# Bounded number of embedding-row gathers in flight, with the row-buffer completion semaphores split per turn

A Trainium2 kernel in raw Bass, reviewed for correctness before it was run.

## The reference

~~~python
import numpy as np
import jax
import jax.numpy as jnp
def _softmax(x, axis=-1):
    return jax.nn.softmax(x, axis=axis)
def _gelu(x):
    return jax.nn.gelu(x, approximate=True)
def _silu(x):
    return jax.nn.silu(x)
def _sigmoid(x):
    return jax.nn.sigmoid(x)
def _layernorm(x, axis=-1, eps=1e-05):
    m = jnp.mean(x, axis=axis, keepdims=True)
    v = jnp.var(x, axis=axis, keepdims=True)
    return (x - m) / jnp.sqrt(v + eps)
def _scatter_add(tgt, idx, src, axis=0):
    return tgt.at[idx].add(src)
def _segment_sum(src, seg, n):
    return jax.ops.segment_sum(src, seg, n)
kernel_name = 'mk_dlrm_tower_d1_rec_r8_0105bd'
def setup_inputs(seed: int=0):
    np.random.seed(seed)
    _w = jnp.asarray
    def _rec_inputs():
        import jax
        import jax.numpy as jnp
        _tk = jax.random.key(seed)
        dense_ctx = jax.random.normal(jax.random.fold_in(_tk, 190), (2048, 16), jnp.float32)
        ids = jnp.stack([jax.random.randint(jax.random.fold_in(_tk, 200 + f), (2048,), 0, v, jnp.int32) for f, v in enumerate([1000, 1250, 1000, 12500, 1000, 125000, 12500, 1000, 1000, 12500, 12500, 1000, 125000, 1000, 125000, 1250, 125000, 1250, 1000, 1250, 1000, 125000, 125000, 1000, 12500, 125000, 1000, 12500, 1250, 12500, 1250, 1000, 1000, 1000, 1000, 1250, 1000, 1250, 1000, 1250])], axis=1)
        tbl_0 = 0.05 * jax.random.normal(jax.random.fold_in(_tk, 500 + 0), (1000, 32), jnp.float32)
        tbl_1 = 0.05 * jax.random.normal(jax.random.fold_in(_tk, 500 + 1), (1250, 32), jnp.float32)
        tbl_2 = 0.05 * jax.random.normal(jax.random.fold_in(_tk, 500 + 2), (1000, 32), jnp.float32)
        tbl_3 = 0.05 * jax.random.normal(jax.random.fold_in(_tk, 500 + 3), (12500, 32), jnp.float32)
        tbl_4 = 0.05 * jax.random.normal(jax.random.fold_in(_tk, 500 + 4), (1000, 32), jnp.float32)
        tbl_5 = 0.05 * jax.random.normal(jax.random.fold_in(_tk, 500 + 5), (125000, 32), jnp.float32)
        tbl_6 = 0.05 * jax.random.normal(jax.random.fold_in(_tk, 500 + 6), (12500, 32), jnp.float32)
        tbl_7 = 0.05 * jax.random.normal(jax.random.fold_in(_tk, 500 + 7), (1000, 32), jnp.float32)
        tbl_8 = 0.05 * jax.random.normal(jax.random.fold_in(_tk, 500 + 8), (1000, 32), jnp.float32)
        tbl_9 = 0.05 * jax.random.normal(jax.random.fold_in(_tk, 500 + 9), (12500, 32), jnp.float32)
        tbl_10 = 0.05 * jax.random.normal(jax.random.fold_in(_tk, 500 + 10), (12500, 32), jnp.float32)
        tbl_11 = 0.05 * jax.random.normal(jax.random.fold_in(_tk, 500 + 11), (1000, 32), jnp.float32)
        tbl_12 = 0.05 * jax.random.normal(jax.random.fold_in(_tk, 500 + 12), (125000, 32), jnp.float32)
        tbl_13 = 0.05 * jax.random.normal(jax.random.fold_in(_tk, 500 + 13), (1000, 32), jnp.float32)
        tbl_14 = 0.05 * jax.random.normal(jax.random.fold_in(_tk, 500 + 14), (125000, 32), jnp.float32)
        tbl_15 = 0.05 * jax.random.normal(jax.random.fold_in(_tk, 500 + 15), (1250, 32), jnp.float32)
        tbl_16 = 0.05 * jax.random.normal(jax.random.fold_in(_tk, 500 + 16), (125000, 32), jnp.float32)
        tbl_17 = 0.05 * jax.random.normal(jax.random.fold_in(_tk, 500 + 17), (1250, 32), jnp.float32)
        tbl_18 = 0.05 * jax.random.normal(jax.random.fold_in(_tk, 500 + 18), (1000, 32), jnp.float32)
        tbl_19 = 0.05 * jax.random.normal(jax.random.fold_in(_tk, 500 + 19), (1250, 32), jnp.float32)
        tbl_20 = 0.05 * jax.random.normal(jax.random.fold_in(_tk, 500 + 20), (1000, 32), jnp.float32)
        tbl_21 = 0.05 * jax.random.normal(jax.random.fold_in(_tk, 500 + 21), (125000, 32), jnp.float32)
        tbl_22 = 0.05 * jax.random.normal(jax.random.fold_in(_tk, 500 + 22), (125000, 32), jnp.float32)
        tbl_23 = 0.05 * jax.random.normal(jax.random.fold_in(_tk, 500 + 23), (1000, 32), jnp.float32)
        tbl_24 = 0.05 * jax.random.normal(jax.random.fold_in(_tk, 500 + 24), (12500, 32), jnp.float32)
        tbl_25 = 0.05 * jax.random.normal(jax.random.fold_in(_tk, 500 + 25), (125000, 32), jnp.float32)
        tbl_26 = 0.05 * jax.random.normal(jax.random.fold_in(_tk, 500 + 26), (1000, 32), jnp.float32)
        tbl_27 = 0.05 * jax.random.normal(jax.random.fold_in(_tk, 500 + 27), (12500, 32), jnp.float32)
        tbl_28 = 0.05 * jax.random.normal(jax.random.fold_in(_tk, 500 + 28), (1250, 32), jnp.float32)
        tbl_29 = 0.05 * jax.random.normal(jax.random.fold_in(_tk, 500 + 29), (12500, 32), jnp.float32)
        tbl_30 = 0.05 * jax.random.normal(jax.random.fold_in(_tk, 500 + 30), (1250, 32), jnp.float32)
        tbl_31 = 0.05 * jax.random.normal(jax.random.fold_in(_tk, 500 + 31), (1000, 32), jnp.float32)
        tbl_32 = 0.05 * jax.random.normal(jax.random.fold_in(_tk, 500 + 32), (1000, 32), jnp.float32)
        tbl_33 = 0.05 * jax.random.normal(jax.random.fold_in(_tk, 500 + 33), (1000, 32), jnp.float32)
        tbl_34 = 0.05 * jax.random.normal(jax.random.fold_in(_tk, 500 + 34), (1000, 32), jnp.float32)
        tbl_35 = 0.05 * jax.random.normal(jax.random.fold_in(_tk, 500 + 35), (1250, 32), jnp.float32)
        tbl_36 = 0.05 * jax.random.normal(jax.random.fold_in(_tk, 500 + 36), (1000, 32), jnp.float32)
        tbl_37 = 0.05 * jax.random.normal(jax.random.fold_in(_tk, 500 + 37), (1250, 32), jnp.float32)
        tbl_38 = 0.05 * jax.random.normal(jax.random.fold_in(_tk, 500 + 38), (1000, 32), jnp.float32)
        tbl_39 = 0.05 * jax.random.normal(jax.random.fold_in(_tk, 500 + 39), (1250, 32), jnp.float32)
        _rk = jax.random.fold_in(_tk, 7)
        W_top1 = 0.0354441 * jax.random.normal(jax.random.fold_in(_tk, 801), (796, 512), jnp.float32)
        W_top2 = 0.0441942 * jax.random.normal(jax.random.fold_in(_tk, 802), (512, 256), jnp.float32)
        W_top3 = 0.0625 * jax.random.normal(jax.random.fold_in(_tk, 803), (256, 1), jnp.float32)
        b_top1 = jnp.zeros((512,), jnp.float32)
        b_top2 = jnp.zeros((256,), jnp.float32)
        return (dense_ctx, ids, tbl_0, tbl_1, tbl_2, tbl_3, tbl_4, tbl_5, tbl_6, tbl_7, tbl_8, tbl_9, tbl_10, tbl_11, tbl_12, tbl_13, tbl_14, tbl_15, tbl_16, tbl_17, tbl_18, tbl_19, tbl_20, tbl_21, tbl_22, tbl_23, tbl_24, tbl_25, tbl_26, tbl_27, tbl_28, tbl_29, tbl_30, tbl_31, tbl_32, tbl_33, tbl_34, tbl_35, tbl_36, tbl_37, tbl_38, tbl_39, W_top1, b_top1, W_top2, b_top2, W_top3)
    dense_ctx, ids, tbl_0, tbl_1, tbl_2, tbl_3, tbl_4, tbl_5, tbl_6, tbl_7, tbl_8, tbl_9, tbl_10, tbl_11, tbl_12, tbl_13, tbl_14, tbl_15, tbl_16, tbl_17, tbl_18, tbl_19, tbl_20, tbl_21, tbl_22, tbl_23, tbl_24, tbl_25, tbl_26, tbl_27, tbl_28, tbl_29, tbl_30, tbl_31, tbl_32, tbl_33, tbl_34, tbl_35, tbl_36, tbl_37, tbl_38, tbl_39, W_top1, b_top1, W_top2, b_top2, W_top3 = _rec_inputs()
    def _L0_rec_setup():
        import jax, jax.numpy as jnp
        import numpy as np
        NUM_FIELDS = 40
        _I_IDX, _J_IDX = np.triu_indices(NUM_FIELDS, k=1)
        key = jax.random.key(seed)
        k1, k2 = jax.random.split(key)
        batch, num_fields, embed_dim = (1024, NUM_FIELDS, 32)
        num_interactions = num_fields * (num_fields - 1) // 2
        embeddings = jax.random.normal(k1, (batch, num_fields, embed_dim), dtype=jnp.float32)
        W = jax.random.normal(k2, (num_interactions, embed_dim, embed_dim), dtype=jnp.float32)
        return {'embeddings': embeddings, 'W': W}
    _L0_rec_all = _L0_rec_setup()
    _L0_rec_in = {k: v for k, v in _L0_rec_all.items() if k in ('W',)}
    del _L0_rec_all
    return {'dense_ctx': dense_ctx, 'ids': ids, 'tbl_0': tbl_0, 'tbl_1': tbl_1, 'tbl_2': tbl_2, 'tbl_3': tbl_3, 'tbl_4': tbl_4, 'tbl_5': tbl_5, 'tbl_6': tbl_6, 'tbl_7': tbl_7, 'tbl_8': tbl_8, 'tbl_9': tbl_9, 'tbl_10': tbl_10, 'tbl_11': tbl_11, 'tbl_12': tbl_12, 'tbl_13': tbl_13, 'tbl_14': tbl_14, 'tbl_15': tbl_15, 'tbl_16': tbl_16, 'tbl_17': tbl_17, 'tbl_18': tbl_18, 'tbl_19': tbl_19, 'tbl_20': tbl_20, 'tbl_21': tbl_21, 'tbl_22': tbl_22, 'tbl_23': tbl_23, 'tbl_24': tbl_24, 'tbl_25': tbl_25, 'tbl_26': tbl_26, 'tbl_27': tbl_27, 'tbl_28': tbl_28, 'tbl_29': tbl_29, 'tbl_30': tbl_30, 'tbl_31': tbl_31, 'tbl_32': tbl_32, 'tbl_33': tbl_33, 'tbl_34': tbl_34, 'tbl_35': tbl_35, 'tbl_36': tbl_36, 'tbl_37': tbl_37, 'tbl_38': tbl_38, 'tbl_39': tbl_39, 'W_top1': W_top1, 'b_top1': b_top1, 'W_top2': W_top2, 'b_top2': b_top2, 'W_top3': W_top3, 'L0_rec_W': _L0_rec_in['W']}
def reference(dense_ctx, ids, tbl_0, tbl_1, tbl_2, tbl_3, tbl_4, tbl_5, tbl_6, tbl_7, tbl_8, tbl_9, tbl_10, tbl_11, tbl_12, tbl_13, tbl_14, tbl_15, tbl_16, tbl_17, tbl_18, tbl_19, tbl_20, tbl_21, tbl_22, tbl_23, tbl_24, tbl_25, tbl_26, tbl_27, tbl_28, tbl_29, tbl_30, tbl_31, tbl_32, tbl_33, tbl_34, tbl_35, tbl_36, tbl_37, tbl_38, tbl_39, W_top1, b_top1, W_top2, b_top2, W_top3, L0_rec_W):
    import jax
    import jax.numpy as jnp
    def _L0_rec_ref(embeddings, W):
        import jax, jax.numpy as jnp
        import numpy as np
        NUM_FIELDS = 40
        _I_IDX, _J_IDX = np.triu_indices(NUM_FIELDS, k=1)
        vi = embeddings[:, _I_IDX, :]
        vj = embeddings[:, _J_IDX, :]
        return jnp.einsum('bke,kef,bkf->bk', vi, W, vj)
    e = jnp.stack([tbl_0[ids[:, 0]], tbl_1[ids[:, 1]], tbl_2[ids[:, 2]], tbl_3[ids[:, 3]], tbl_4[ids[:, 4]], tbl_5[ids[:, 5]], tbl_6[ids[:, 6]], tbl_7[ids[:, 7]], tbl_8[ids[:, 8]], tbl_9[ids[:, 9]], tbl_10[ids[:, 10]], tbl_11[ids[:, 11]], tbl_12[ids[:, 12]], tbl_13[ids[:, 13]], tbl_14[ids[:, 14]], tbl_15[ids[:, 15]], tbl_16[ids[:, 16]], tbl_17[ids[:, 17]], tbl_18[ids[:, 18]], tbl_19[ids[:, 19]], tbl_20[ids[:, 20]], tbl_21[ids[:, 21]], tbl_22[ids[:, 22]], tbl_23[ids[:, 23]], tbl_24[ids[:, 24]], tbl_25[ids[:, 25]], tbl_26[ids[:, 26]], tbl_27[ids[:, 27]], tbl_28[ids[:, 28]], tbl_29[ids[:, 29]], tbl_30[ids[:, 30]], tbl_31[ids[:, 31]], tbl_32[ids[:, 32]], tbl_33[ids[:, 33]], tbl_34[ids[:, 34]], tbl_35[ids[:, 35]], tbl_36[ids[:, 36]], tbl_37[ids[:, 37]], tbl_38[ids[:, 38]], tbl_39[ids[:, 39]]], axis=1)
    z = _L0_rec_ref(e, L0_rec_W)
    z = z.reshape(z.shape[0], -1)
    h = jnp.concatenate([z, dense_ctx], axis=1)
    h = jnp.maximum(h @ W_top1 + b_top1, 0.0)
    h = jnp.maximum(h @ W_top2 + b_top2, 0.0)
    y = h @ W_top3
    return y
_drawn_inputs = setup_inputs
def setup_inputs(seed=0):
    import zlib
    import numpy as np
    out = dict(_drawn_inputs(seed))
    spreads = {'b_top1': (0.0, 0.1), 'b_top2': (0.0, 0.1)}
    factors = {}
    for name, (base, spread) in spreads.items():
        noise = np.random.default_rng([zlib.crc32(name.encode()), seed]).standard_normal(out[name].shape)
        drawn = base * np.exp(spread * noise) if base else spread * noise
        out[name] = jnp.asarray(drawn.astype(out[name].dtype))
    for name, factor in factors.items():
        out[name] = (out[name] * factor).astype(out[name].dtype)
    return out
~~~

## The kernel before

This version passed the check below.

~~~python
import math
from contextlib import ExitStack
import numpy as np
import concourse.bass as bass
from concourse import mybir
F32 = mybir.dt.float32
BF16 = mybir.dt.bfloat16
I32 = mybir.dt.int32
I16 = mybir.dt.int16
ACT = mybir.ActivationFunctionType
ALU = mybir.AluOpType
PART = 128
BATCH, FIELDS, EMB, DENSE = 2048, 40, 32, 16
HID1, HID2 = 512, 256
CHUNK = 512
CHUNKS = BATCH // CHUNK
Q = PART // EMB
GROUPS = FIELDS // Q
GATHERS = CHUNK // EMB
PAIRS = FIELDS * (FIELDS - 1) // 2
PER_KT = EMB // Q
DENSE_ROW = Q * (PER_KT - 1)
M1, M2 = HID1 // PART, HID2 // PART
MIXES = ((0, 1, 1, 1), (0, 0, 0, 1), (1, 1, 0, 0))
def plan_quads():
    quads = []
    for p in range(GROUPS // 2):
        c, g = 2 * p, 2 * p + 1
        mix = [("mix", p, k) for k in range(len(MIXES))]
        both = [[(0, g, ("group", c)), (1, g, mix[2]), (2, c, mix[1]), (3, c, mix[1])],
                [(0, c, ("group", g)), (1, c, mix[0]), (3, g, ("group", g)), (2, g, mix[2])]]
        of_c = [[(r, c, ("group", other)) for r in range(Q)] for other in range(c)]
        of_g = [[(r, g, ("group", other)) for r in range(Q)] for other in range(c)]
        quads += of_c + of_g[:2] + both + of_g[2:]
    return quads
def fields_of(tile):
    if tile[0] == "group":
        return [tile[1] * Q + q for q in range(Q)]
    return [(2 * tile[1] + side) * Q + q for q, side in enumerate(MIXES[tile[2]])]
def groups_in(tile):
    return {field // Q for field in fields_of(tile)}
QUAD = plan_quads()
QUADS = len(QUAD)
TOTAL = CHUNKS * QUADS
KT = -(-QUADS // PER_KT)
assert QUADS % PER_KT < PER_KT and {frozenset((g * Q + r, f)) for quad in QUAD for r, g, tile in quad for f in fields_of(tile)
                                    if f != g * Q + r} == {frozenset((a, b)) for b in range(FIELDS) for a in range(b)}
def groups_of(n):
    return {g for g in range(GROUPS) for _, moving, tile in QUAD[n] if g == moving or g in groups_in(tile)}
def mixed_of(n):
    return next((tile[1] for _, _, tile in QUAD[n] if tile[0] == "mix"), None)
def first_quad(g):
    return next(n for n in range(QUADS) if g in groups_of(n))
def last_quad(g):
    return [n for n in range(QUADS) if g in groups_of(n)][-1]
MIXED = [[n for n in range(QUADS) if mixed_of(n) == p] for p in range(GROUPS // 2)]
ROW_SLOTS, ET_SLOTS, PROD_SLOTS, IDS_SLOTS = 4, 14, 3, 3
PAIR_BANKS = 3
TRANSPOSE_AHEAD = 1
LOADS = [(0, 3), (3, 10), (10, 21), (21, 36), (36, QUADS)]
LAYERS = [(KT, M1), (M1, M2), (M2, 1)]
MLP_OUTS = M1 + M2 + 1
MLP_STEPS = [(layer_, m_, k_) for layer_, (ins_, outs_) in enumerate(LAYERS)
             for m_ in range(outs_) for k_ in range(ins_)]
def mlp_out(layer, m):
    return sum(outs for _, outs in LAYERS[:layer]) + m
HOT_ROWS = 1000
HOT_FIELDS = [0, 2, 4, 7, 8, 11, 13, 18, 20, 23, 26, 31, 32, 33, 34, 36]
PERM = HOT_FIELDS + [f for f in range(FIELDS) if f not in HOT_FIELDS]
HOT_GROUPS = len(HOT_FIELDS) // Q
HOT_COUNT = (4, 4, 4, 4)
HOTS = [(t, g) for t in range(CHUNKS) for g in range(HOT_COUNT[t])]
GATHERED = [(t, g) for t in range(CHUNKS) for g in range(HOT_COUNT[t], GROUPS)]
UNITS, PARTS_OF = 8, 3
HOT_SLOTS = 4
SPLITS = [(g, part) for g in range(HOT_GROUPS) for part in range(PARTS_OF - 1)]
def batches(t, steps):
    tiles = {}
    for step in steps:
        tiles.setdefault(step[1:4], []).append(step)
    made = []
    for at, tile in enumerate(tiles.values()):
        if t == CHUNKS - 1:
            starts = list(range(0, len(tile) - (at == 0), 2))
        else:
            starts = list(range(0, len(tile) - 1, 2)) if HOT_COUNT[t + 1] < HOT_GROUPS else [0, 4] if at < 2 else [0]
        made += [tile[a:b] for a, b in zip(starts, starts[1:] + [len(tile)])]
    return made
CYCLES = [(0,)] + [(at, at + 1) for at in range(1, TOTAL - 1, 2)] + [(TOTAL - 1,)]
def plan_sides():
    sides = {at: [] for at in range(TOTAL)}
    for h, at in ((2, 0), (3, 2)):
        for u in range(UNITS):
            sides[at + u // HOT_SLOTS].append(("hot", h, u))
    own = HOT_COUNT[0]
    units = [("hot", h, u) for h in range(own, own + HOT_COUNT[1]) for u in range(UNITS)]
    for k, unit in enumerate(units):
        sides[UNITS_FROM + k // 3 * 4 + k % 3].append(unit)
    for t in range(1, CHUNKS):
        steps = batches(t, [("mlp", t - 1) + step for step in MLP_STEPS])
        hots = [h for h, (t_, _) in enumerate(HOTS) if t_ == t + 1]
        twos = range(t * QUADS + 1, (t + 1) * QUADS, 2)
        blocks = []
        for batch in steps:
            blocks.append(batch)
            if batch[-1][2] == 0 and batch[-1][3] < len(hots) and batch[-1][4] == KT - 1:
                blocks += [(hots[batch[-1][3]], u) for u in range(0, UNITS, 2)]
        assert len(blocks) <= len(twos)
        for at, block in zip(twos, blocks):
            if isinstance(block, tuple):
                h, u = block
                sides[at].append(("hot", h, u))
                sides[at + 1].append(("hot", h, u + 1))
            else:
                sides[at] += block
    for k, n in enumerate(EARLY_AT):
        sides[(CHUNKS - 1) * QUADS + n].append(("mlp", CHUNKS - 1, 0, 0, k))
    return sides
UNITS_FROM = 7
EARLY_AT = (41, 41, 43, 45, 47)
SIDES = plan_sides()
def plan_look_ups():
    parts = {at: [] for at in range(TOTAL)}
    spread = 0
    for at, items in SIDES.items():
        for kind, *step in items:
            if kind == "hot":
                for part in range(PARTS_OF):
                    if HOTS[step[0]][0] == 1:
                        parts[UNITS_FROM + spread // 9 * 4 + max(0, spread % 9 - 1) // 2].append((*step, part))
                        spread += 1
                    else:
                        parts[at].append((*step, part))
    return parts
LOOK_UPS = plan_look_ups()
EARLY = [("mlp", CHUNKS - 1, 0, 0, k) for k in range(len(EARLY_AT))]
def by_scalar(h, u):
    t, g = HOTS[h]
    return [g > 1 and u == 5, ((h - HOT_COUNT[0]) * UNITS + u) % 3 > 0, u % 2 == 1][min(t, 2)]
def made_until(h, u, scalar):
    return sum(by_scalar(h_, u_) == scalar for h_ in range(len(HOTS)) for u_ in range(UNITS) if (h_, u_) <= (h, u))
MADE_AHEAD = 4
MAKES = {at: [] for at in range(TOTAL)}
MAKES[0] = [(2, u) for u in range(HOT_SLOTS, UNITS)]
for unit in range(UNITS):
    MAKES[3 if by_scalar(3, unit) else 1 + unit // HOT_SLOTS].append((3, unit))
for side_at, items in SIDES.items():
    for item in items:
        if item[0] == "hot" and HOTS[item[1]][0] > 1:
            MAKES[side_at - MADE_AHEAD].append(item[1:])
        elif item[0] == "hot" and HOTS[item[1]][0] == 1:
            MAKES[side_at - (2 if by_scalar(*item[1:]) else 4)].append(item[1:])
def steps_of(at):
    return [item for item in SIDES[at] if item[0] == "mlp"]
def use_of(item):
    return ("hot", item[1]) if item[0] == "hot" else ("mlp", item[1], mlp_out(item[2], item[3]))
USES = list(dict.fromkeys([("hot", 0), ("hot", 1)] + [use_of(item) for at in SIDES for item in SIDES[at]]))
USE_BEFORE = dict(zip(USES[1:], USES))
LAST_MADE = {unit[0]: at for at, made in MAKES.items() for unit in made}
IDS_AT = {}
for later in range(IDS_SLOTS + 2, len(HOTS)):
    IDS_AT.setdefault(LAST_MADE[later - IDS_SLOTS] + 2, []).append(later)
MIXED_AT = {t * QUADS + first_quad(2 * p + 1) - (2 if p == 0 else 0): (t, p) for t in range(CHUNKS) for p in range(GROUPS // 2)
            if (t, p) != (0, 0)}
FIRST_MIXES = [(0, 0, 0, 1), (0, 1, 0, 3), (0, 2, 2, 4), (1, 0, 1, 2), (1, 0, 2, 4), (1, 1, 3, 4), (1, 2, 0, 2)]
assert all({q for side_, k_, a, b in FIRST_MIXES if (side_, k_) == (side, k) for q in range(a, b)} ==
           {q for q in range(Q) if MIXES[k][q] == side} for side in range(2) for k in range(len(MIXES)))
PARTS_AT = list(range(GATHERS))
TWO_WORK, STEP_WORK, UNIT_WORK, PRODUCT_WORK = 4.25, 0.86, 0.62, 1.15
FIRST_AHEAD, LAST_AHEAD = 23, 6
def plan_work():
    now, halves, begins = 0, [], []
    for cycle in CYCLES:
        items = [item[0] for at in cycle for item in SIDES[at]]
        end = now + TWO_WORK * len(cycle) / 2 + STEP_WORK * items.count("mlp") + UNIT_WORK * items.count("hot")
        end = max(end, now + 2 * len(cycle) * PRODUCT_WORK)
        begins += [now, end - 3 * PRODUCT_WORK][:len(cycle)]
        halves += [now + 1.5 * PRODUCT_WORK, now + 2.5 * PRODUCT_WORK, end - PRODUCT_WORK, end][:2 * len(cycle)]
        now = end
    return halves, begins
def plan_gathers():
    _, begins = plan_work()
    needed = [begins[t * QUADS + first_quad(g) - TRANSPOSE_AHEAD] - LAST_AHEAD for t, g in GATHERED]
    due, now = [], -FIRST_AHEAD
    while len(due) < GATHERS * len(GATHERED):
        pace, k = min(((needed[k] - now) / (GATHERS * (k + 1) - len(due)), k) for k in range(len(due) // GATHERS, len(GATHERED)))
        due += [now + pace * i for i in range(GATHERS * (k + 1) - len(due))]
        now = needed[k]
    return due
HALVES_DONE, GATHERS_DUE = plan_work()[0], plan_gathers()
def halves_due(k, m):
    return sum(done <= GATHERS_DUE[k * GATHERS + m] for done in HALVES_DONE)
def units_due(k, m):
    return math.floor(2 * UNITS * (1 + GATHERS_DUE[k * GATHERS + m] / (FIRST_AHEAD - 5)))
def wait(engine, semaphore, count):
    if count > 0:
        engine.wait_ge(semaphore, count)
def hots_until(t, g):
    return HOTS.index((t, g)) + 1
def gathered_until(t, g):
    return sum(h <= (t, g) for h in GATHERED)
def build(nc, ids, bases, table, hot_ids, hot_table, dense, wt, w1, b1, w2, b2, w3, out):
    ctx = ExitStack()
    with ctx:
        def sb(name, shape, dt=F32):
            return ctx.enter_context(nc.sbuf_tensor(name, shape, dt))
        def sem(name):
            return ctx.enter_context(nc.semaphore(name))
        weights = sb("weights", [PART, QUADS, PART])
        rows = sb("rows", [PART, ROW_SLOTS, CHUNK])
        eT = sb("eT", [PART, ET_SLOTS + len(MIXES), CHUNK])
        prods = sb("prods", [PART, PROD_SLOTS, Q, CHUNK])
        zs = sb("zs", [PART, 2, KT, CHUNK])
        h1s = sb("h1s", [PART, M1, CHUNK])
        h2s = sb("h2s", [PART, M2, CHUNK])
        y_s = sb("y_s", [PART, CHUNK // Q])
        w1s = sb("w1s", [PART, KT, HID1])
        w2s = sb("w2s", [PART, M1, HID2])
        w3s = sb("w3s", [PART, M2])
        b1s = sb("b1s", [PART, M1])
        b2s = sb("b2s", [PART, M2])
        idx = sb("idx", [PART, GROUPS, CHUNKS, GATHERS], I32)
        base = sb("base", [PART, GROUPS], I32)
        dense_s = sb("dense_s", [DENSE, CHUNK])
        ids16 = sb("ids16", [PART, IDS_SLOTS, Q, CHUNK], I16)
        code = sb("code", [PART, UNITS], I32)
        minus_code = sb("minus_code", [PART, UNITS])
        ones = sb("ones", [PART, 1])
        hot = sb("hot", [PART, HOT_SLOTS, Q, CHUNK], BF16)
        parts = sb("parts", [PART, HOT_GROUPS, PARTS_OF, Q * UNITS * EMB], BF16)
        select = sb("select", [PART, EMB + DENSE_ROW])
        place = sb("place", [DENSE, Q, EMB])
        tps = ctx.enter_context(nc.psum_tensor("tps", [PART, PAIR_BANKS, 2, CHUNK], F32))
        zps = ctx.enter_context(nc.psum_tensor("zps", [PART, CHUNK], F32))
        mlp_ps = ctx.enter_context(nc.psum_tensor("mlp_ps", [PART, CHUNK], F32))
        spare = zs[:, :, :, :].rearrange("p a k c -> p (a k c)")
        group_cols = Q * UNITS * EMB
        raw_parts = [spare[:, g * group_cols:(g + 1) * group_cols] for g in range(HOT_GROUPS)]
        part_of = [[parts[:, g, part, :] for part in range(PARTS_OF)] for g in range(HOT_GROUPS)]
        between_banks = [mlp_ps[:, :]] * MLP_OUTS
        last_banks = [mlp_ps[:, :]] + [tps[:, at // 2, at % 2, :] for at in range(MLP_OUTS - 1)]
        ids_loaded = sem("ids_loaded")
        ids_based = sem("ids_based")
        rows_gathered = [sem(f"rows_gathered{s}") for s in range(ROW_SLOTS)]
        w_loaded = [sem(f"w_loaded{s}") for s in range(len(LOADS))]
        hot_ids_loaded = [sem(f"hot_ids_loaded{s}") for s in range(IDS_SLOTS)]
        hot_table_loaded = [sem(f"hot_table_loaded{g}") for g in range(HOT_GROUPS)]
        rounded = sem("rounded")
        remainder = sem("remainder")
        hot_made_dve = sem("hot_made_dve")
        hot_made_act = sem("hot_made_act")
        codes_turned = sem("codes_turned")
        distances = sem("distances")
        hot_used = sem("hot_used")
        hot_drained = sem("hot_drained")
        code_built = sem("code_built")
        consts_built = sem("consts_built")
        place_built = sem("place_built")
        mlp_loaded = sem("mlp_loaded")
        dense_loaded = sem("dense_loaded")
        transposed = sem("transposed")
        mixed = sem("mixed")
        mixed_first = sem("mixed_first")
        t_filled = sem("t_filled")
        multiplied = sem("multiplied")
        reduced = sem("reduced")
        z_drained = sem("z_drained")
        mlp_filled = sem("mlp_filled")
        mlp_drained = sem("mlp_drained")
        y_stored = sem("y_stored")
        gather_order = list(dict.fromkeys(g for _, g in GATHERED))
        def based_at(g):
            return gather_order.index(g) + 1
        def slot_free(engine, k):
            if k >= ET_SLOTS:
                t, g = divmod(k - ET_SLOTS, GROUPS)
                engine.wait_ge(multiplied, 2 * (t * QUADS + last_quad(g) + 1))
        def slot_of(t, g):
            return (t * GROUPS + g) % ET_SLOTS
        def group_there(engine, t, g):
            if g < HOT_COUNT[t]:
                engine.wait_ge(hot_drained, hots_until(t, g))
            else:
                engine.wait_ge(transposed, gathered_until(t, g))
        def groups_there(engine, t, n):
            for g in sorted(groups_of(n)):
                if first_quad(g) == n:
                    group_there(engine, t, g)
        block = ctx.enter_context(nc.Block())
        @block.sync
        def _(sp):
            def load_ids(h):
                t, g = HOTS[h]
                if h >= IDS_SLOTS:
                    wait(sp, hot_made_dve, made_until(h - IDS_SLOTS, UNITS - 1, False))
                    wait(sp, hot_made_act, made_until(h - IDS_SLOTS, UNITS - 1, True))
                sp.dma_start(ids16[:, h % IDS_SLOTS].rearrange("p q c -> p (q c)"),
                             hot_ids[0, g, t].partition_broadcast(PART)).then_inc(hot_ids_loaded[h % IDS_SLOTS], 16)
            def load_dense(t):
                wait(sp, reduced, (t - 1) * QUADS + PER_KT * (KT - 1) + 1)
                sp.dma_start(dense_s[:, :], dense[:, t * CHUNK:(t + 1) * CHUNK]).then_inc(dense_loaded, 16)
            def load_weights(a, b):
                for (from_, to), loaded in list(zip(LOADS, w_loaded))[a:b]:
                    sp.dma_start(weights[:, from_:to, :], wt[:, from_:to, :]).then_inc(loaded, 16)
            def mix(t, p):
                for g in (2 * p, 2 * p + 1):
                    group_there(sp, t, g)
                t_, p_ = divmod(t * len(MIXED) + p - 1, len(MIXED))
                wait(sp, multiplied, 2 * (t_ * QUADS + MIXED[p_][-1] + 1))
                for k, sides in enumerate(MIXES):
                    for side in range(2):
                        part = slice(EMB * sides.index(side), EMB * (sides.index(side) + sides.count(side)))
                        sp.dma_start(eT[part, ET_SLOTS + k, :],
                                     eT[part, slot_of(t, 2 * p + side), :]).then_inc(mixed, 16)
            def load_table(g):
                sp.dma_start(raw_parts[g], hot_table[:, g]).then_inc(hot_table_loaded[g], 16)
            sp.dma_start(idx[:], ids).then_inc(ids_loaded, 16)
            sp.dma_start(base[:], bases).then_inc(ids_loaded, 16)
            load_table(0)
            load_ids(0)
            load_table(1)
            load_ids(1)
            load_weights(0, 1)
            load_table(2)
            load_ids(2)
            load_table(3)
            load_weights(1, 2)
            load_ids(3)
            load_weights(2, len(LOADS))
            load_ids(4)
            for dst, src in ((w1s, w1), (w2s, w2), (w3s, w3), (b1s, b1), (b2s, b2)):
                sp.dma_start(dst[:], src).then_inc(mlp_loaded, 16)
            load_dense(0)
            for at in range(TOTAL):
                for h in IDS_AT.get(at, []):
                    load_ids(h)
                if at in MIXED_AT:
                    mix(*MIXED_AT[at])
                if at > 0 and at % QUADS == 0:
                    load_dense(at // QUADS)
        @block.gpsimd
        def _(pool):
            pool.iota(code[:, :], pattern=[[1, UNITS]], base=0, channel_multiplier=UNITS).then_inc(code_built, 1)
            pool.memset(place[:, :, :], 0.0).then_inc(place_built, 1)
            pool.wait_ge(place_built, 1)
            pool.affine_select(out=place[:, :, DENSE_ROW:], in_=place[:, :, DENSE_ROW:], compare_op=ALU.not_equal,
                               fill=1.0, base=0, pattern=[[-Q, Q], [-1, Q]],
                               channel_multiplier=1).then_inc(place_built, 1)
            for k, (t, g) in enumerate(GATHERED):
                wait(pool, ids_based, based_at(g))
                wait(pool, transposed, k - ROW_SLOTS + 1)
                for m in range(GATHERS):
                    if m in PARTS_AT:
                        if GATHERS_DUE[k * GATHERS + m] < 0:
                            wait(pool, hot_used, units_due(k, m))
                        else:
                            wait(pool, multiplied, halves_due(k, m))
                    pool.indirect_dma_start(
                        rows[:, k % ROW_SLOTS, m * EMB:(m + 1) * EMB], None, table,
                        bass.IndirectOffsetOnAxis(ap=idx[:, g, t, m:m + 1], axis=0),
                    ).then_inc(rows_gathered[k % ROW_SLOTS], 16)
        @block.scalar
        def _(act):
            def split_at(g, part):
                return SPLITS.index((g, part)) + 1
            def drain_z(t, kt):
                if t == 0 and kt == 0:
                    act.wait_ge(remainder, len(SPLITS))
                act.wait_ge(reduced, t * QUADS + min((kt + 1) * PER_KT, QUADS))
                act.activation(zs[:, t % 2, kt, :], zps[:, :], ACT.Copy).then_inc(z_drained, 1)
            def drain_mlp(t, banks, layer, m):
                out_tile = mlp_out(layer, m)
                act.wait_ge(mlp_filled, t * MLP_OUTS + out_tile + 1)
                if layer < 2:
                    dst, bias = [(h1s, b1s), (h2s, b2s)][layer]
                    act.activation(dst[:, m, :], banks[out_tile], ACT.Relu,
                                   bias=bias[:, m:m + 1]).then_inc(mlp_drained, 1)
                else:
                    wait(act, y_stored, t * 16)
                    act.activation(y_s[:, :], banks[out_tile][:, 0:CHUNK // Q],
                                   ACT.Copy).then_inc(mlp_drained, 1)
                    act.wait_ge(mlp_drained, t * MLP_OUTS + MLP_OUTS)
                    act.dma_start(out[0:1, t * CHUNK:(t + 1) * CHUNK].rearrange("o (q b) -> (o q) b", q=Q),
                                  y_s[0:PART:EMB, :]).then_inc(y_stored, 16)
            def round_part(g, part):
                if part == 0:
                    act.wait_ge(hot_table_loaded[g], 16)
                else:
                    act.wait_ge(remainder, split_at(g, part - 1))
                act.activation(part_of[g][part], raw_parts[g], ACT.Copy).then_inc(rounded, 1)
            def make_unit(h, u):
                if u == [by_scalar(h, u_) for u_ in range(UNITS)].index(True):
                    act.wait_ge(hot_ids_loaded[h % IDS_SLOTS], 16 * (h // IDS_SLOTS + 1))
                act.wait_ge(hot_used, h * UNITS + u - HOT_SLOTS + 1)
                columns = hot[:, (h * UNITS + u) % HOT_SLOTS].rearrange("p q c -> p (q c)")
                act.activation(columns, ids16[:, h % IDS_SLOTS].rearrange("p q c -> p (q c)"), ACT.Abs,
                               bias=minus_code[:, u:u + 1]).then_inc(distances, 1)
                act.wait_ge(distances, made_until(h, u, True))
                act.activation(columns, columns, ACT.Relu, scale=-1.0, bias=ones[:, 0:1]).then_inc(hot_made_act, 1)
            def mix_first(side):
                act.wait_ge(hot_drained, side + 1)
                for side_, k, a, b in FIRST_MIXES:
                    if side_ == side:
                        part = slice(EMB * a, EMB * b)
                        act.activation(eT[part, ET_SLOTS + k, :], eT[part, slot_of(0, side), :],
                                       ACT.Copy).then_inc(mixed_first, 1)
            def drain_hot(h):
                t, g = HOTS[h]
                act.wait_ge(hot_used, (h + 1) * UNITS)
                slot_free(act, t * GROUPS + g)
                act.activation(eT[:, slot_of(t, g), :], mlp_ps[:, :], ACT.Copy).then_inc(hot_drained, 1)
            def drain_sums(at):
                if at >= 0 and (at % QUADS == QUADS - 1 or at % QUADS % PER_KT == PER_KT - 1):
                    drain_z(at // QUADS, at % QUADS // PER_KT)
            def drain_tiles(steps):
                for _, t, layer, m, k in steps:
                    if k == LAYERS[layer][0] - 1:
                        drain_mlp(t, between_banks, layer, m)
            round_part(0, 0)
            round_part(0, 1)
            act.wait_ge(code_built, 1)
            act.activation(minus_code[:, :], code[:, :], ACT.Copy, scale=-1.0).then_inc(codes_turned, 1)
            round_part(1, 0)
            round_part(1, 1)
            round_part(2, 0)
            drain_hot(0)
            mix_first(0)
            drain_hot(1)
            round_part(2, 1)
            mix_first(1)
            round_part(3, 0)
            act.wait_ge(codes_turned, 1)
            act.wait_ge(consts_built, 2 + Q)
            make_unit(2, 5)
            round_part(3, 1)
            for cycle in CYCLES:
                at = cycle[0]
                if at == QUADS + 1:
                    act.wait_ge(mlp_loaded, 16 * 5)
                units = [unit for quad in cycle for unit in MAKES[quad] if by_scalar(*unit) and unit != (2, 5)]
                for unit in units:
                    if HOTS[unit[0]][0] < 2:
                        make_unit(*unit)
                drain_tiles(steps_of(at))
                drain_sums(at - 1)
                if len(cycle) == 2:
                    drain_sums(at)
                for kind, *step in [item for quad in cycle for item in SIDES[quad]]:
                    if kind == "hot" and step[1] == UNITS - 1:
                        drain_hot(step[0])
                for unit in units:
                    if HOTS[unit[0]][0] > 1:
                        make_unit(*unit)
            drain_z(CHUNKS - 1, KT - 1)
            for layer, (_, outs) in enumerate(LAYERS):
                for m in range(outs):
                    drain_mlp(CHUNKS - 1, last_banks, layer, m)
            act.wait_ge(y_stored, 16 * CHUNKS)
        @block.vector
        def _(dve):
            def rest(g, part):
                dve.wait_ge(rounded, SPLITS.index((g, part)) + 1)
                if part == 1:
                    dve.wait_ge(remainder, SPLITS.index((g, 0)) + 1)
                dst = raw_parts[g] if part == 0 else part_of[g][2]
                dve.tensor_tensor(dst, raw_parts[g], part_of[g][part], ALU.subtract).then_inc(remainder, 1)
            def make_unit(h, u):
                if h == 0 and u == 0:
                    dve.wait_ge(code_built, 1)
                if u == [by_scalar(h, u_) for u_ in range(UNITS)].index(False):
                    dve.wait_ge(hot_ids_loaded[h % IDS_SLOTS], 16 * (h // IDS_SLOTS + 1))
                wait(dve, hot_used, h * UNITS + u - HOT_SLOTS + 1)
                dve.tensor_scalar(hot[:, (h * UNITS + u) % HOT_SLOTS], ids16[:, h % IDS_SLOTS],
                                  code[:, u:u + 1], None, ALU.is_equal).then_inc(hot_made_dve, 1)
            def transpose(k):
                t, g = GATHERED[k]
                dve.wait_ge(rows_gathered[k % ROW_SLOTS], (k // ROW_SLOTS + 1) * (16 * GATHERS))
                slot_free(dve, t * GROUPS + g)
                dve.transpose(eT[:, slot_of(t, g), :], rows[:, k % ROW_SLOTS, :]).then_inc(transposed, 1)
            dve.wait_ge(ids_loaded, 32)
            for g in gather_order:
                group = idx[:, g].rearrange("p t m -> p (t m)")
                dve.tensor_tensor(group, group, base[:, g:g + 1].to_broadcast([PART, CHUNKS * GATHERS]),
                                  ALU.add).then_inc(ids_based, 1)
            dve.memset(select[:, :], 0.0).then_inc(consts_built, 1)
            dve.wait_ge(consts_built, 1)
            for q in range(Q):
                dve.memset(select[EMB * q:EMB * (q + 1), DENSE_ROW + q:DENSE_ROW + q + 1],
                           1.0).then_inc(consts_built, 1)
            dve.memset(ones[:, :], 1.0).then_inc(consts_built, 1)
            rest(0, 0)
            for u in range(2):
                make_unit(0, u)
            rest(0, 1)
            for u in range(2, UNITS):
                make_unit(0, u)
                if u == 4:
                    rest(1, 0)
            rest(1, 1)
            for u in range(UNITS):
                make_unit(1, u)
            rest(2, 0)
            for u in range(HOT_SLOTS):
                make_unit(2, u)
            rest(2, 1)
            done = 0
            for at in range(TOTAL):
                t, n = divmod(at, QUADS)
                ahead = min(at + TRANSPOSE_AHEAD, TOTAL - 1)
                ahead = (ahead // QUADS, max(max(groups_of(n)) for n in range(ahead % QUADS + 1)))
                while done < len(GATHERED) and GATHERED[done] <= ahead:
                    transpose(done)
                    done += 1
                groups_there(dve, t, n)
                if mixed_of(n) is not None:
                    if at < 2:
                        dve.wait_ge(mixed_first, len(FIRST_MIXES))
                    else:
                        dve.wait_ge(mixed, 16 * 2 * len(MIXES) * (t * len(MIXED) + mixed_of(n)))
                for half in range(2):
                    a, b = [slot_of(t, tile[1]) if tile[0] == "group" else ET_SLOTS + tile[2]
                            for _, _, tile in QUAD[n][2 * half:2 * half + 2]]
                    tiles = eT[:, a, :].unsqueeze(1).to_broadcast([PART, 2, CHUNK]) if a == b else eT[:, a:b + 1:b - a, :]
                    dve.wait_ge(t_filled, 2 * at + half + 1)
                    dve.tensor_tensor(prods[:, at % PROD_SLOTS, 2 * half:2 * half + 2, :],
                                      tps[:, (2 * at + half) % PAIR_BANKS, :, :], tiles, ALU.mult).then_inc(multiplied, 1)
                if at == 0:
                    rest(3, 0)
                for unit in MAKES[at]:
                    if not by_scalar(*unit):
                        make_unit(*unit)
                if at == 0:
                    rest(3, 1)
        @block.tensor
        def _(pe):
            def transform(at):
                t, n = divmod(at, QUADS)
                if t == 0 and n in [a for a, _ in LOADS]:
                    pe.wait_ge(w_loaded[[a for a, _ in LOADS].index(n)], 16)
                groups_there(pe, t, n)
                for half in range(2):
                    wait(pe, multiplied, 2 * at + half - PAIR_BANKS + 1)
                    for bank, (r, g, _) in enumerate(QUAD[n][2 * half:2 * half + 2]):
                        part = slice(EMB * r, EMB * (r + 1))
                        last = pe.matmul(tps[:, (2 * at + half) % PAIR_BANKS, bank, :], weights[part, n, :],
                                         eT[part, slot_of(t, g), :], start=True, stop=True)
                    last.then_inc(t_filled, 1)
            def add_dense(t):
                pe.wait_ge(dense_loaded, 16 * (t + 1))
                if t == 0:
                    pe.wait_ge(place_built, 2)
                for r in range(Q):
                    pe.matmul(zps[EMB * r:EMB * (r + 1), :], place[:, r, :],
                              dense_s[:, :], start=True, stop=False)
            def reduce(at):
                t, n = divmod(at, QUADS)
                kt, slot = divmod(n, PER_KT)
                if slot == 0:
                    wait(pe, z_drained, t * KT + kt)
                    if kt == KT - 1:
                        add_dense(t)
                pe.wait_ge(multiplied, 2 * at + 2)
                off = DENSE_ROW - Q * slot
                for bank, (r, _, _) in enumerate(QUAD[n]):
                    last = pe.matmul(zps[EMB * r:EMB * (r + 1), :], select[:, off:off + EMB],
                                     prods[:, at % PROD_SLOTS, bank, :],
                                     start=kt < KT - 1 and slot == 0, stop=slot == PER_KT - 1 or n == QUADS - 1)
                last.then_inc(reduced, 1)
            def bank_free(use):
                kind, *before = USE_BEFORE[use]
                if kind == "hot":
                    pe.wait_ge(hot_drained, before[0] + 1)
                else:
                    pe.wait_ge(mlp_drained, before[0] * MLP_OUTS + before[1] + 1)
            def look_up(h, u, part):
                t, g = HOTS[h]
                at = h * UNITS + u
                if part == 0:
                    if u == 0 and h > 0:
                        bank_free(("hot", h))
                    if by_scalar(h, u):
                        pe.wait_ge(hot_made_act, made_until(h, u, True))
                    else:
                        pe.wait_ge(hot_made_dve, made_until(h, u, False))
                if t == 0 and u == 0:
                    if part < 2:
                        pe.wait_ge(rounded, SPLITS.index((g, part)) + 1)
                    else:
                        pe.wait_ge(remainder, SPLITS.index((g, 1)) + 1)
                for q in range(Q):
                    col = (q * UNITS + u) * EMB
                    last = pe.matmul(mlp_ps[EMB * q:EMB * (q + 1), :], part_of[g][part][:, col:col + EMB],
                                     hot[:, at % HOT_SLOTS, q, :], start=u == 0 and part == 0,
                                     stop=u == UNITS - 1 and part == PARTS_OF - 1)
                if part == PARTS_OF - 1:
                    last.then_inc(hot_used, 1)
            def look_ups(at):
                for step in LOOK_UPS[at]:
                    look_up(*step)
            def mlp(t, banks, layer, m, k):
                out_tile = mlp_out(layer, m)
                if k == 0 and banks is between_banks:
                    bank_free(("mlp", t, out_tile))
                if m == 0 and layer > 0:
                    pe.wait_ge(mlp_drained, t * MLP_OUTS + mlp_out(layer - 1, k) + 1)
                if layer == 0 and m == 0:
                    pe.wait_ge(z_drained, t * KT + k + 1)
                end = k == LAYERS[layer][0] - 1
                if layer < 2:
                    last = pe.matmul(banks[out_tile], [w1s, w2s][layer][:, k, m * PART:(m + 1) * PART],
                                     [zs[:, t % 2, k, :], h1s[:, k % M1, :]][layer], start=k == 0, stop=end)
                else:
                    for q in range(Q):
                        last = pe.matmul(banks[out_tile][EMB * q:EMB * q + 1, 0:CHUNK // Q], w3s[:, k:k + 1],
                                         h2s[:, k, q * CHUNK // Q:(q + 1) * CHUNK // Q], start=k == 0, stop=end)
                if end:
                    last.then_inc(mlp_filled, 1)
            for h in range(2):
                for u in range(UNITS):
                    for part in range(PARTS_OF):
                        look_up(h, u, part)
            pe.wait_ge(consts_built, 1 + Q)
            for cycle in CYCLES:
                at = cycle[0]
                steps = steps_of(at)
                if at == QUADS + 1:
                    pe.wait_ge(mlp_loaded, 16 * 5)
                together = len(steps) > 0
                transform(at)
                if not together and at > 0:
                    reduce(at - 1)
                for _, t, layer, m, k in steps:
                    mlp(t, between_banks, layer, m, k)
                look_ups(at)
                if len(cycle) == 2:
                    transform(at + 1)
                if together:
                    reduce(at - 1)
                if len(cycle) == 2:
                    reduce(at)
                    look_ups(at + 1)
            reduce(TOTAL - 1)
            wait(pe, mlp_drained, (CHUNKS - 1) * MLP_OUTS)
            for layer, (ins, outs) in enumerate(LAYERS):
                for k in range(ins):
                    for m in range(outs):
                        if ("mlp", CHUNKS - 1, layer, m, k) not in EARLY:
                            mlp(CHUNKS - 1, last_banks, layer, m, k)
def kernel(**inputs):
    import concourse.bacc as bacc
    from concourse.bass_utils import run_bass_kernel_spmd
    x = {name: np.asarray(a) for name, a in inputs.items()}
    ids = x["ids"][:, PERM].reshape(CHUNKS, GATHERS, EMB, GROUPS, Q).transpose(4, 2, 3, 0, 1)
    ids = ids.reshape(PART, GROUPS, CHUNKS, GATHERS)
    tables = [x[f"tbl_{f}"] for f in range(FIELDS)]
    first = np.cumsum([0] + [len(a) for a in tables[:-1]], dtype=np.int32)
    bases = np.repeat(first[PERM].reshape(GROUPS, Q).T, EMB, axis=0)
    hot_ids = np.ascontiguousarray(x["ids"][:, HOT_FIELDS]).view(np.int16)
    hot_ids = hot_ids.reshape(CHUNKS, CHUNK, HOT_GROUPS, Q, 2).transpose(4, 2, 0, 3, 1)
    hot_table = np.zeros((HOT_GROUPS, Q, PART * UNITS, EMB), tables[0].dtype)
    for at, f in enumerate(HOT_FIELDS):
        hot_table[at // Q, at % Q, :HOT_ROWS] = tables[f]
    hot_table = hot_table.reshape(HOT_GROUPS, Q, PART, UNITS * EMB).transpose(2, 0, 1, 3)
    number = {}
    for a in range(FIELDS):
        for b in range(a + 1, FIELDS):
            number[a, b] = len(number)
    w = x["L0_rec_W"]
    wt = np.zeros((Q, EMB, QUADS, Q, EMB), w.dtype)
    w1 = np.zeros((KT, PART, HID1), x["W_top1"].dtype)
    met = set()
    for n in range(QUADS):
        for r, g, tile in QUAD[n]:
            for q, place in enumerate(fields_of(tile)):
                a, b = PERM[place], PERM[g * Q + r]
                if a == b or number[min(a, b), max(a, b)] in met:
                    continue
                met.add(number[min(a, b), max(a, b)])
                k = number[min(a, b), max(a, b)]
                wt[r, :, n, q, :] = w[k].T if a < b else w[k]
                w1[n // PER_KT, EMB * r + Q * (n % PER_KT) + q] = x["W_top1"][k]
    for d in range(DENSE):
        w1[KT - 1, EMB * (d // Q) + DENSE_ROW + d % Q] = x["W_top1"][PAIRS + d]
    arrays = {
        "ids": ids,
        "bases": bases,
        "table": np.concatenate(tables),
        "hot_ids": hot_ids.reshape(2, HOT_GROUPS, CHUNKS, Q * CHUNK),
        "hot_table": hot_table.reshape(PART, HOT_GROUPS, Q * UNITS * EMB),
        "dense": x["dense_ctx"].T,
        "wt": wt.reshape(PART, QUADS, PART),
        "w1": w1.transpose(1, 0, 2),
        "b1": x["b_top1"].reshape(M1, PART).T,
        "w2": x["W_top2"].reshape(M1, PART, HID2).transpose(1, 0, 2),
        "b2": x["b_top2"].reshape(M2, PART).T,
        "w3": x["W_top3"].reshape(M2, PART).T,
    }
    arrays = {f"in_{name}": np.ascontiguousarray(a) for name, a in arrays.items()}
    nc = bacc.Bacc("TRN2", target_bir_lowering=False, num_devices=1)
    aps = {name: nc.dram_tensor(name, a.shape, mybir.dt.from_np(a.dtype), kind="ExternalInput").ap()
           for name, a in arrays.items()}
    out = nc.dram_tensor("out_y", (BATCH, 1), F32, kind="ExternalOutput").ap()
    build(nc, aps["in_ids"], aps["in_bases"], aps["in_table"], aps["in_hot_ids"],
          aps["in_hot_table"], aps["in_dense"], aps["in_wt"],
          aps["in_w1"], aps["in_b1"], aps["in_w2"], aps["in_b2"], aps["in_w3"], out.rearrange("b o -> o b"))
    r = run_bass_kernel_spmd(nc, [arrays], core_ids=[0])
    return r.results[0]["out_y"]
~~~

## The change

The change keeps at most two indirect gathers outstanding on the Pool queue, so that row gathers do not flood the DMA engines that weight loads and other transfers also use. Each row slot gets two completion semaphores, and gather `m` signals `rows_gathered[slot][m % IN_FLIGHT]`. Before issuing a gather, Pool waits until the gather two places earlier has landed, with slot, turn and count given by `landed`. The transpose on the Vector engine then waits for both turns of its slot, each at half the former total.

~~~diff
--- before.py
+++ after.py
@@ -165,8 +165,9 @@
 FIRST_MIXES = [(0, 0, 0, 1), (0, 1, 0, 3), (0, 2, 2, 4), (1, 0, 1, 2), (1, 0, 2, 4), (1, 1, 3, 4), (1, 2, 0, 2)]
 assert all({q for side_, k_, a, b in FIRST_MIXES if (side_, k_) == (side, k) for q in range(a, b)} ==
            {q for q in range(Q) if MIXES[k][q] == side} for side in range(2) for k in range(len(MIXES)))
 PARTS_AT = list(range(GATHERS))
+IN_FLIGHT = 2
 TWO_WORK, STEP_WORK, UNIT_WORK, PRODUCT_WORK = 4.25, 0.86, 0.62, 1.15
 FIRST_AHEAD, LAST_AHEAD = 23, 6
 def plan_work():
     now, halves, begins = 0, [], []
@@ -189,8 +190,11 @@
     return due
 HALVES_DONE, GATHERS_DUE = plan_work()[0], plan_gathers()
 def halves_due(k, m):
     return sum(done <= GATHERS_DUE[k * GATHERS + m] for done in HALVES_DONE)
+def landed(k, m):
+    i = k * GATHERS + m
+    return i // GATHERS % ROW_SLOTS, i % IN_FLIGHT, 16 * (i // GATHERS // ROW_SLOTS * GATHERS + i % GATHERS) // IN_FLIGHT + 16
 def units_due(k, m):
     return math.floor(2 * UNITS * (1 + GATHERS_DUE[k * GATHERS + m] / (FIRST_AHEAD - 5)))
 def wait(engine, semaphore, count):
     if count > 0:
@@ -240,9 +244,9 @@
         between_banks = [mlp_ps[:, :]] * MLP_OUTS
         last_banks = [mlp_ps[:, :]] + [tps[:, at // 2, at % 2, :] for at in range(MLP_OUTS - 1)]
         ids_loaded = sem("ids_loaded")
         ids_based = sem("ids_based")
-        rows_gathered = [sem(f"rows_gathered{s}") for s in range(ROW_SLOTS)]
+        rows_gathered = [[sem(f"rows_gathered{s}_{turn}") for turn in range(IN_FLIGHT)] for s in range(ROW_SLOTS)]
         w_loaded = [sem(f"w_loaded{s}") for s in range(len(LOADS))]
         hot_ids_loaded = [sem(f"hot_ids_loaded{s}") for s in range(IDS_SLOTS)]
         hot_table_loaded = [sem(f"hot_table_loaded{g}") for g in range(HOT_GROUPS)]
         rounded = sem("rounded")
@@ -350,16 +354,19 @@
                 wait(pool, ids_based, based_at(g))
                 wait(pool, transposed, k - ROW_SLOTS + 1)
                 for m in range(GATHERS):
                     if m in PARTS_AT:
+                        if k * GATHERS + m >= IN_FLIGHT:
+                            slot, turn, count = landed(k, m - IN_FLIGHT)
+                            pool.wait_ge(rows_gathered[slot][turn], count)
                         if GATHERS_DUE[k * GATHERS + m] < 0:
                             wait(pool, hot_used, units_due(k, m))
                         else:
                             wait(pool, multiplied, halves_due(k, m))
                     pool.indirect_dma_start(
                         rows[:, k % ROW_SLOTS, m * EMB:(m + 1) * EMB], None, table,
                         bass.IndirectOffsetOnAxis(ap=idx[:, g, t, m:m + 1], axis=0),
-                    ).then_inc(rows_gathered[k % ROW_SLOTS], 16)
+                    ).then_inc(rows_gathered[k % ROW_SLOTS][m % IN_FLIGHT], 16)
         @block.scalar
         def _(act):
             def split_at(g, part):
                 return SPLITS.index((g, part)) + 1
@@ -473,9 +480,10 @@
                 dve.tensor_scalar(hot[:, (h * UNITS + u) % HOT_SLOTS], ids16[:, h % IDS_SLOTS],
                                   code[:, u:u + 1], None, ALU.is_equal).then_inc(hot_made_dve, 1)
             def transpose(k):
                 t, g = GATHERED[k]
-                dve.wait_ge(rows_gathered[k % ROW_SLOTS], (k // ROW_SLOTS + 1) * (16 * GATHERS))
+                for turn in range(IN_FLIGHT):
+                    dve.wait_ge(rows_gathered[k % ROW_SLOTS][turn], (k // ROW_SLOTS + 1) * (16 * GATHERS // IN_FLIGHT))
                 slot_free(dve, t * GROUPS + g)
                 dve.transpose(eT[:, slot_of(t, g), :], rows[:, k % ROW_SLOTS, :]).then_inc(transposed, 1)
             dve.wait_ge(ids_loaded, 32)
             for g in gather_order:
~~~

## The check

The check is the build for the chip, then a run in the instruction-level simulator with its race detector on. The run must end, and the outputs must be finite and agree with the reference within bounds. The ways it can end:

A. it passes
B. a data race: two accesses to the same memory (SBUF, PSUM or DRAM) that nothing orders, a PSUM bank conflict among them
C. a semaphore race: a wait that different increments can meet, or an increment or clear that is not ordered with a wait and can change what the wait sees
D. deadlock or hang: instructions wait on each other for ever, whether the build finds the cycle, the simulator stops, or the run times out
E. NaN or inf turns up in an output or on the way
F. wrong values: finite, but they differ from the reference by more than the check allows
G. a read of memory that was never written or still holds another tile's data, or an access out of bounds
H. the build refuses the kernel: no space, an operand or instruction that the hardware rules do not allow, or a check of the builder such as low-precision accumulation
I. the chip stops the program with an error

## The review, before the run

The numbers are `CHUNK = 512`, `EMB = 32`, so `GATHERS = 16`, with `ROW_SLOTS = 4` and `IN_FLIGHT = 2`. Each tile issues eight gathers on turn 0 and eight on turn 1, each adding 16.

**1. Pool's new wait, `pool.wait_ge(rows_gathered[slot][turn], count)`.**

The waiting point is gather `i = k*16 + m - 2`. The count is `16 * (i // GATHERS // ROW_SLOTS * GATHERS + i % GATHERS) // IN_FLIGHT + 16`. `*` and `//` bind equally and from the left, so 16 multiplies the sum before the halving.

Let `r` be the number of earlier uses of the slot and `j = i % 16`. The formula gives `128*r + 8*j + 16`. The semaphore holds `128*r + 16*(j//2) + 16` once gather `i` has landed.

- For even `j` the two are equal: `j=0` gives 16, `j=2` gives 32, `j=14` gives 128.
- For odd `j` the formula is 8 too high: `j=1` gives 24 against 16, `j=3` gives 40 against 32, `j=15` gives 136 against 128.

Pool's first tile, `k = 0`, slot 0:

- `m=0` and `m=1` have no landing wait. They bring turn 0 and turn 1 to 16 each.
- `m=2` waits for turn 0 ≥ 16, which is met. It brings turn 0 to 32.
- `m=3` calls `landed(0, 1)`, which returns `(0, 1, 24)`. Turn 1 has been raised only by `m=1`, so it stands at 16.

The only increments that could lift turn 1 of slot 0 past 16 come from `m=3` itself and later odd gathers. All of them follow this wait in Pool's in-order stream. The wait can never be met.

The other conditions do not change this. `units_due(0, 3)` is negative because `GATHERS_DUE` starts near -23, so `hot_used` does not gate. `ids_based` is met early.

**2. What the other engines do then.**

The first gathered tile is `(0, 4)`, and group 4 first appears in quad 8. With `TRANSPOSE_AHEAD = 1`, the Vector engine calls `transpose(0)` at `at = 7`. It waits for turn 0 ≥ 128 while turn 0 stays at 32. `transposed` stays at 0, so TensorE stops in `transform`. ScalarE stops on `reduced` or `hot_used`, and the remaining loads on SP follow. Nothing outside Pool can release it.

**3. Points that hold.**

- The transpose totals are right: `(k // 4 + 1) * (16 * 16 // 2)` is 128 per use per turn, matching eight gathers of 16.
- `m % IN_FLIGHT` equals `i % IN_FLIGHT`, because 16 is even.
- Negative `m - IN_FLIGHT` at a tile boundary is safe, since `i` is formed from the whole index and falls in the previous tile and slot.
- With exact counts, one gather per semaphore would be in flight. That avoids the ambiguity of a partial count over two DMAs which the Trainium skill's page "DMA: Bandwidth & Descriptors" describes.
- Reuse of `rows` is still ordered by `wait(pool, transposed, k - ROW_SLOTS + 1)`.
- Four extra semaphores leave the total below the 256 on the core, of which some are reserved.
- `zps`, `tps`, `mlp_ps`, the hot look-ups, the weights and the MLP are untouched, as are layouts, dtypes and numerics.
- No race or unwritten read arises before the stall, because the earlier instructions keep their former order.

**Least trusted place:** the count returned by `landed` for odd gathers. Halving `i % GATHERS` with floor division before multiplying by 16 would give the right value.

A smaller chance remains that a tool objects to the count 24 in its own terms, as a semaphore or builder complaint, before the stall is reported.

A 2%, B 1%, C 4%, D 89%, E 0.5%, F 0.5%, G 1%, H 1.5%, I 0.5%

Forecast: D.

## The result

The version deadlocked.

~~~text
DeadlockException: Deadlock detected!
simulate(): machine quiescent with 12 timeline(s) still parked — deadlock:
  core 0 I-2310: parked on SemWait { wait: SyncWait { sync_type: semaphore, id: 140, ant_name: Some("reduced"), wait_mode: sem_ge_imm, wait_value: Some(8), wait_reg: None }, receive_overhead_ns: 8 }
  core 0 I-2312: parked on DeviceAcquire { device: Engine { engine: Activation, component: WAIT_STAGE }, role: OTHER, parts: DeviceParts { mask: 65535, mode: 0 } }
  core 0 I-2314: parked on DeviceAcquire { device: Engine { engine: Activation, component: WAIT_STAGE }, role: OTHER, parts: DeviceParts { mask: 65535, mode: 0 } }
  core 0 I-2316: parked on DeviceAcquire { device: Engine { engine: Activation, component: WAIT_STAGE }, role: OTHER, parts: DeviceParts { mask: 65535, mode: 0 } }
  core 0 I-2318: parked on DeviceAcquire { device: Engine { engine: Activation, component: WAIT_STAGE }, role: OTHER, parts: DeviceParts { mask: 65535, mode: 0 } }
  core 0 I-2320: parked on DeviceAcquire { device: Engine { engine: Activation, component: WAIT_STAGE }, role: OTHER, parts: DeviceParts { mask: 65535, mode: 0 } }
  core 0 I-2322: parked on DeviceAcquire { device: Engine { engine: Activation, component: WAIT_STAGE }, role: OTHER, parts: DeviceParts { mask: 65535, mode: 0 } }
  core 0 I-2324: parked on DeviceAcquire { device: Engine { engine: Activation, component: WAIT_STAGE }, role: OTHER, parts: DeviceParts { mask: 65535, mode: 0 } }
  core 0 I-2817: parked on SemWait { wait: SyncWait { sync_type: semaphore, id: 102, ant_name: Some("rows_gathered0_0"), wait_mode: sem_ge_imm, wait_value: Some(128), wait_reg: None }, receive_overhead_ns: 11 }
  core 0 I-307: parked on SemWait { wait: SyncWait { sync_type: semaphore, id: 103, ant_name: Some("rows_gathered0_1"), wait_mode: sem_ge_imm, wait_value: Some(24), wait_reg: None }, receive_overhead_ns: 8 }
  core 0 I-4381: parked on SemWait { wait: SyncWait { sync_type: semaphore, id: 135, ant_name: Some("transposed"), wait_mode: sem_ge_imm, wait_value: Some(1), wait_reg: None }, receive_overhead_ns: 12 }
  core 0 I-93: parked on SemWait { wait: SyncWait { sync_type: semaphore, id: 135, ant_name: Some("transposed"), wait_mode: sem_ge_imm, wait_value: Some(1), wait_reg: None }, receive_overhead_ns: 0 }
  Core 0: PL waits for an instruction of its own.
  Core 0: PL is stuck at I-307 (RegisterMove, just before kernel.py:365): rows_gathered0_1 (Sem103) is 16 and must be >= 24. PL I-308 (DMACopy, kernel.py:365) would add 16, but comes 1 instruction after this wait, on the same engine; 46 more instructions would add to it.
[cut]
~~~

## The repair

A later version passed the same check. Against the failing version:

~~~diff
--- before.py
+++ after.py
@@ -193,7 +193,7 @@
     return sum(done <= GATHERS_DUE[k * GATHERS + m] for done in HALVES_DONE)
 def landed(k, m):
     i = k * GATHERS + m
-    return i // GATHERS % ROW_SLOTS, i % IN_FLIGHT, 16 * (i // GATHERS // ROW_SLOTS * GATHERS + i % GATHERS) // IN_FLIGHT + 16
+    return i // GATHERS % ROW_SLOTS, i % IN_FLIGHT, 16 * ((i // GATHERS // ROW_SLOTS * GATHERS + i % GATHERS) // IN_FLIGHT + 1)
 def units_due(k, m):
     return math.floor(2 * UNITS * (1 + GATHERS_DUE[k * GATHERS + m] / (FIRST_AHEAD - 5)))
 def wait(engine, semaphore, count):
~~~

## Why

**The fault.** The cause is the count that `landed` returns:

`16 * (i // GATHERS // ROW_SLOTS * GATHERS + i % GATHERS) // IN_FLIGHT + 16`

`*` and `//` have equal precedence and group from the left. The sum is therefore multiplied by 16 first and halved afterwards, so the rounding down never happens per gather. Let `r` be the earlier uses of the slot and `j = i % 16`. The result is `128*r + 8*j + 16`.

Gather `i` raises its own semaphore to `128*r + 16*(j//2) + 16`, because each turn receives every second gather and each adds 16. The two agree for even `j`. For odd `j` the count is 8 too high.

**How the message arises.** In Pool's first tile, `m=0` and `m=1` skip the landing wait. `m=2` waits for 16 on turn 0, which is met. At `m=3` the call `landed(0, 1)` gives slot 0, turn 1, count 24.

- In code order the waiter comes first: `pool.wait_ge(rows_gathered[slot][turn], count)`.
- The holder comes after it on the same engine: the `indirect_dma_start` of the same trip, which would add the next 16 to that semaphore.

So Pool waits for an instruction of its own. The tool says the same: `rows_gathered0_1 (Sem103) is 16 and must be >= 24`, and I-308 "would add 16, but comes 1 instruction after this wait, on the same engine". Only `r = 0, j = 1` gives 24, so I-307 belongs to `k=0, m=3`. The tool's total also fits. Of 24 gathered tiles, six use slot 0, with eight gathers each on turn 1, which makes 48. One has landed, one is I-308, and 46 remain.

**The other parked instructions follow.**

- The wait for 128 on `rows_gathered0_0` is the Vector engine's `transpose(0)`, called at `at = 7` because group 4 first appears in quad 8.
- The two waits for `transposed` ≥ 1 are, by elimination, TensorE in `groups_there` at quad 8 and SP in `mix`. Pool and the Vector engine are parked elsewhere. The log does not say which number is which.
- ScalarE waits for `reduced` ≥ 8 in `drain_z(0, 0)`. `reduce(7)` follows `transform(8)` in TensorE's stream and also needs the products of quad 7.
- The seven `WAIT_STAGE` entries are Activation instructions queued behind that wait.

**The repair.** The one changed line halves before multiplying: `16 * ((... ) // IN_FLIGHT + 1)`. It gives `128*r + 16*(j//2) + 16`, exactly the value after gather `i`. Even `j` is unchanged, and odd `j` drops by 8.

This is a cure and not a silencing. Every landing wait in Pool is now met by gathers already issued, and it still requires gather `i` to have landed, so at most two are outstanding. The later version passed.

The split semaphores, the transpose totals of 128 per use and turn, and the `units_due` and `halves_due` gates are not at fault; the repair left them alone.

**Not settled.** The failing run stops at the wait for the first odd gather, so later odd counts, such as 136 against 128, were never reached.

## On a chip

Yes, the chip would hang too: the count of 24 can be reached only by a gather that Pool issues after the wait, whatever the timing. This rests on the code's order within Pool's stream, and the Trainium skill's page "Debugging Trainium Hangs" lists unsatisfiable semaphore waits among the causes of hangs; no chip run is shown.

## The review in hindsight

The review was right in cause, place and letter. The deciding step was to write the count as a closed form, `128*r + 8*j + 16`, and set it beside the value the semaphore really holds, for odd as well as even `j`. The even cases agree, so a check of only the first waiting trip (`m=2`, count 16) would have passed the line. The second waiting trip shows "`landed(0, 1)`, which returns `(0, 1, 24)`" against 16.

It also closed the escape route by asking which instructions could still raise turn 1 of slot 0, and found that all of them stand behind the wait. Its account of the stall on the Vector engine at `at = 7` and of ScalarE on `reduced` fits the log.

One reason is thin. It said `units_due(0, 3)` is negative "because `GATHERS_DUE` starts near -23", without working out the pace of the following gathers. This does not affect the forecast, because the landing wait stands before the `units_due` wait in the same trip.

## What to carry to other kernels

When one semaphore is split into several that take turns, compute the wait's count for at least one event of every turn and compare it with the sum of that semaphore's increments issued before the wait. A count that is not a multiple of the increment, such as 24 where each gather adds 16, really demands part of the next increment. If every remaining increment is issued after the wait by the waiting engine itself, the wait is never met. Where `*` and `//` stand in a row, read them from the left: here multiplying before dividing lost the rounding that was needed.
